# A change to a kernel

A Trainium2 kernel in Tile. Each change is traced through the code before it is run; then its result is given, and at the end why.

## The inputs

From the reference program:

~~~python
kernel_name = 'mk_conv_attn_hybrid_d2_conv_nhwc256_ae8ea6'
~~~

The reference program's inputs, by name, type and shape:

~~~text
x: float32 [4, 32, 96, 256]
L0_conv_t_in_w: float32 [1024, 256]
L0_conv_t_conv_w: float32 [512, 4]
L0_conv_t_conv_b: float32 [512]
L0_conv_t_xproj_w: float32 [48, 512]
L0_conv_t_dt_w: float32 [512, 16]
L0_conv_t_dt_b: float32 [512]
L0_conv_t_A_log: float32 [512, 16]
L0_conv_t_D: float32 [512]
L0_conv_t_out_w: float32 [256, 512]
L0_conv_d_in_w: float32 [1024, 256]
L0_conv_d_conv_w: float32 [512, 4]
L0_conv_d_conv_b: float32 [512]
L0_conv_d_xproj_w: float32 [48, 512]
L0_conv_d_dt_w: float32 [512, 16]
L0_conv_d_dt_b: float32 [512]
L0_conv_d_A_log: float32 [512, 16]
L0_conv_d_D: float32 [512]
L0_conv_d_out_w: float32 [256, 512]
L1_attn_Wt: float32 [256, 32]
L1_attn_Wx: float32 [256, 32]
L1_attn_bh: float32 [32]
L1_attn_Wa: float32 [32, 1]
L1_attn_ba: float32 [1]
L1_ffn_W_gat: float32 [256, 16]
L1_ffn_att_src: float32 [4, 4]
L1_ffn_att_dst: float32 [4, 4]
L1_ffn_b_gat: float32 [16]
L1_ffn_ln_gamma: float32 [16]
L1_ffn_ln_beta: float32 [16]
L1_ffn_W1: float32 [4, 256, 512]
L1_ffn_b1: float32 [4, 512]
L1_ffn_W2: float32 [4, 512, 256]
L1_ffn_b2: float32 [4, 256]
L1_ffn_edge_index: int32 [2, 1048576]
~~~

## The kernel

This version passes the check below. Parts that the changes do not touch are left out, as marked.

~~~python
from contextlib import ExitStack
import concourse.bass as bass
import concourse.tile as tile
from concourse import bass_isa, mybir
from concourse._compat import with_exitstack
F32 = mybir.dt.float32
I32 = mybir.dt.int32
AF = mybir.ActivationFunctionType
ALU = mybir.AluOpType
AX = mybir.AxisListType
PSUM = bass.MemoryType.PSUM
P = 128
B, NV, S, C = 4, 32, 96, 256
TOK = NV * S
M = B * TOK
NT = TOK // P
KC = C // P
DI, DS, DR, DCONV = 512, 16, 16, 4
EC = DI // P
GN_G = 32
T = 384
SG = 4
U_ATT = 32
R_ATT = P // U_ATT
JB = 512
NJ = TOK // JB
HEADS, NEXP, FF = 4, 4, 512
HF = HEADS * NEXP
NE = 1048576
ECH = 4
EW = NE // P // ECH
EU, EG = 64, 2
NH = M // P
SRC_BITS = 14
VALID = 1 << (2 * SRC_BITS)
ROW = HEADS + HF
def mamba_weights(nc, pool, w, name):
    t = {}
    def load(key, shape, ap):
        t[key] = pool.tile(shape, F32, tag=f"{name}_{key}", name=f"{name}_{key}")
        nc.sync.dma_start(t[key], ap)
    load("in", [P, KC, 2 * DI], w["in_wT"].rearrange("(k p) e -> p k e", p=P))
    load("conv", [P, EC, DCONV], w["conv_w"].rearrange("(c p) k -> p c k", p=P))
    load("convb", [P, EC], w["conv_b"])
    load("xproj", [P, EC, DR + 2 * DS], w["xproj_wT"].rearrange("(c p) f -> p c f", p=P))
    load("dt", [DR, DI], w["dt_wT"])
    load("dtb", [P, EC], w["dt_b"])
    load("A", [P, EC, DS], w["A_log"].rearrange("(c p) s -> p c s", p=P))
    load("D", [P, EC], w["D"])
    load("out", [P, EC, C], w["out_wT"].rearrange("(c p) d -> p c d", p=P))
    nc.scalar.activation(t["A"], t["A"], AF.Exp)
    nc.vector.tensor_scalar(t["A"], t["A"], -1.0, None, ALU.mult)
    return t
def mamba_block(nc, pools, w, ident, xin, L):
    wk, st, ps, ps_y = pools
    nseq = T // L
    xc = wk.tile([P, EC, T], F32, tag="xc", name="xc", bufs=2)
    zs = wk.tile([P, EC, T], F32, tag="zs", name="zs", bufs=2)
    for e in range(2 * EC):
        px = ps.tile([P, T], F32, tag="pp", name="px")
        for k in range(KC):
            nc.tensor.matmul(px, w["in"][:, k, e * P:(e + 1) * P], xin[:, k, :],
                             start=(k == 0), stop=(k == KC - 1))
        if e >= EC:
            nc.scalar.activation(zs[:, e - EC, :], px, AF.Silu)
            continue
        acc = xc[:, e, :]
        nc.scalar.activation(acc, px, AF.Identity, bias=w["convb"][:, e:e + 1],
                             scale=w["conv"][:, e, DCONV - 1:DCONV])
        a3 = acc.rearrange("p (q l) -> p q l", l=L)
        p3 = px.rearrange("p (q l) -> p q l", l=L)
        for j in range(1, DCONV):
            nc.vector.scalar_tensor_tensor(
                a3[:, :, j:], p3[:, :, :L - j], w["conv"][:, e, DCONV - 1 - j:DCONV - j],
                a3[:, :, j:], ALU.mult, ALU.add)
        nc.scalar.activation(acc, acc, AF.Silu)
    pd = ps.tile([P, T], F32, tag="pp", name="pd")
    NF = DR + 2 * DS
    for e in range(EC):
        nc.tensor.matmul(pd[:NF, :], w["xproj"][:, e, :], xc[:, e, :],
                         start=(e == 0), stop=(e == EC - 1))
    dbl = wk.tile([NF, T], F32, tag="dbl", name="dbl", bufs=2)
    nc.vector.tensor_copy(dbl, pd[:NF, :])
    dt = wk.tile([P, EC, T], F32, tag="dt", name="dt", bufs=2)
    for e in range(EC):
        pt = ps.tile([P, T], F32, tag="pp", name="pt")
        nc.tensor.matmul(pt, w["dt"][:, e * P:(e + 1) * P], dbl[:DR, :], start=True, stop=True)
        nc.vector.tensor_scalar(dt[:, e, :], pt, w["dtb"][:, e:e + 1], None, ALU.add)
    ua = st.tile([P, EC, T], F32, tag="dB", name="ua")
    ub = st.tile([P, EC, T], F32, tag="h", name="ub")
    nc.scalar.activation(ua, dt, AF.Abs)
    nc.scalar.activation(ua, ua, AF.Exp, scale=-1.0)
    nc.vector.tensor_scalar(ub, ua, 1.0, None, ALU.add)
    nc.vector.scalar_tensor_tensor(ua, ub, 1.0, ua, ALU.subtract, ALU.subtract)
    nc.scalar.activation(ub, ub, AF.Ln)
    nc.vector.tensor_tensor(ub, ub, ua, ALU.subtract)
    nc.vector.scalar_tensor_tensor(dt, dt, 0.0, ub, ALU.max, ALU.add)
    dtu = wk.tile([P, EC, T], F32, tag="dtu", name="dtu", bufs=1)
    nc.vector.tensor_tensor(dtu, dt, xc, ALU.mult)
    py = [ps_y.tile([P, T], F32, tag=f"py{e}", name=f"py{e}") for e in range(EC)]
    for g in range(DS // SG):
        bc = []
        for o, name in ((DR, "bB"), (DR + DS, "bC")):
            t = st.tile([P, SG, T], F32, tag=name, name=name)
            for s in range(SG):
                r = o + g * SG + s
                pb = ps.tile([P, T], F32, tag="pb", name="pb")
                nc.tensor.matmul(pb, ident[:NF, r:r + 1].to_broadcast([NF, P]), dbl,
                                 start=True, stop=True)
                nc.scalar.copy(t[:, s, :], pb)
            bc.append(t)
        for e in range(EC):
            dA = st.tile([P, SG, T], F32, tag="dA", name="dA")
            for s in range(SG):
                nc.scalar.activation(dA[:, s, :], dt[:, e, :], AF.Exp,
                                     scale=w["A"][:, e, g * SG + s:g * SG + s + 1])
            nc.gpsimd.memset(dA.rearrange("p s (q l) -> p (s q) l", l=L)[:, :, 0:1], 0.0)
            dB = st.tile([P, SG, T], F32, tag="dB", name="dB")
            mul = nc.gpsimd if e == EC - 1 else nc.vector
            mul.tensor_tensor(dB, bc[0], dtu[:, e, :].unsqueeze(1).to_broadcast([P, SG, T]),
                              ALU.mult)
            h = st.tile([P, SG, T], F32, tag="h", name="h")
            nc.vector.tensor_tensor_scan(
                h.rearrange("p s t -> p (s t)"), dA.rearrange("p s t -> p (s t)"),
                dB.rearrange("p s t -> p (s t)"), 0.0, ALU.mult, ALU.add)
            nc.vector.tensor_tensor(h, h, bc[1], ALU.mult)
            for s in range(SG):
                nc.tensor.matmul(py[e], ident, h[:, s, :], start=(g == 0 and s == 0),
                                 stop=(g == DS // SG - 1 and s == SG - 1))
    yv = wk.tile([P, EC, T], F32, tag="yv", name="yv", bufs=1)
    for e in range(EC):
        nc.vector.scalar_tensor_tensor(yv[:, e, :], xc[:, e, :], w["D"][:, e:e + 1], py[e],
                                       ALU.mult, ALU.add)
    nc.vector.tensor_tensor(yv, yv, zs, ALU.mult)
    return yv
def layer0(tc, ident, a, x1):
    nc = tc.nc
    with ExitStack() as ctx:
        const = ctx.enter_context(tc.tile_pool(name="l0c", bufs=1))
        xp = ctx.enter_context(tc.tile_pool(name="l0x", bufs=1))
        wk = ctx.enter_context(tc.tile_pool(name="l0w", bufs=1))
        st = ctx.enter_context(tc.tile_pool(name="l0s", bufs=2))
        ps = ctx.enter_context(tc.tile_pool(name="l0p", bufs=2, space=PSUM))
        ps_y = ctx.enter_context(tc.tile_pool(name="l0y", bufs=1, space=PSUM))
        pools = (wk, st, ps, ps_y)
        gavg = const.tile([P, P], F32, tag="gavg", name="gavg")
        nc.sync.dma_start(gavg, a["gavg"])
        eps = const.tile([P, 1], F32, tag="eps", name="eps")
        nc.vector.memset(eps, 1e-5)
        wt = mamba_weights(nc, const, a["t"], "t")
        wd = mamba_weights(nc, const, a["d"], "d")
        for b in range(B):
            xn = xp.tile([P, KC, TOK], F32, tag="xn", name="xn")
            NB = TOK // 512
            stats = wk.tile([P, KC, NB, 6], F32, tag="gst", name="gst")
            mv = wk.tile([P, KC, 2], F32, tag="gmv", name="gmv")
            for k in range(KC):
                nc.sync.dma_start(xn[:, k, :], a["xT"][k * P:(k + 1) * P, b, :])
                for i in range(NB):
                    nc.vector.bn_stats(stats[:, k, i, :], xn[:, k, i * 512:(i + 1) * 512])
                nc.vector.bn_aggr(mv[:, k, :], stats[:, k].rearrange("p n s -> p (n s)"))
            gm = wk.tile([P, KC], F32, tag="gm", name="gm")
            gv = wk.tile([P, KC], F32, tag="gv", name="gv")
            pg = ps.tile([P, T], F32, tag="pp", name="pg")
            nc.tensor.matmul(pg[:, :KC], gavg, mv[:, :, 0], start=True, stop=True)
            nc.vector.tensor_copy(gm, pg[:, :KC])
            nc.vector.tensor_tensor(gv, mv[:, :, 0], gm, ALU.subtract)
            nc.vector.tensor_tensor(gv, gv, gv, ALU.mult)
            nc.vector.tensor_tensor(gv, gv, mv[:, :, 1], ALU.add)
            pg2 = ps.tile([P, T], F32, tag="pp", name="pg2")
            nc.tensor.matmul(pg2[:, :KC], gavg, gv, start=True, stop=True)
            rs = wk.tile([P, KC], F32, tag="rs", name="rs")
            nc.scalar.activation(rs, pg2[:, :KC], AF.Sqrt, bias=eps)
            nc.vector.reciprocal(rs, rs)
            for k in range(KC):
                nc.vector.tensor_scalar(xn[:, k, :], xn[:, k, :], gm[:, k:k + 1], rs[:, k:k + 1],
                                        ALU.subtract, ALU.mult)
            xt = xp.tile([P, KC, S, NV], F32, tag="xt", name="xt")
            nv = T // S
            for i in range(TOK // T):
                yv = mamba_block(nc, pools, wt, ident, xn[:, :, i * T:(i + 1) * T], S)
                for k in range(KC):
                    po = ps.tile([P, T], F32, tag="pp", name="po")
                    for e in range(EC):
                        nc.tensor.matmul(po, wt["out"][:, e, k * P:(k + 1) * P], yv[:, e, :],
                                         start=(e == 0), stop=(e == EC - 1))
                    nc.scalar.copy(xt[:, k, :, i * nv:(i + 1) * nv].rearrange("p s v -> p v s"),
                                   po.rearrange("p (v s) -> p v s", s=S))
            ns = T // NV
            nq = P // NV
            xtf = xt.rearrange("p k s v -> p k (s v)")
            for i in range(TOK // T):
                xr = wk.tile([P, T // P, C], F32, tag="xr", name="xr", bufs=2)
                for q in range(T // P):
                    s0 = i * ns + q * nq
                    nc.sync.dma_start(xr[:, q, :],
                                      a["x"][b, :, s0:s0 + nq, :].rearrange("v s c -> s v c"))
                yv = mamba_block(nc, pools, wd, ident, xtf[:, :, i * T:(i + 1) * T], NV)
                for q in range(T // P):
                    s0 = i * ns + q * nq
                    po = ps.tile([P, T], F32, tag="pp", name="po2")
                    for e in range(EC):
                        nc.tensor.matmul(po[:, :C], yv[:, e, q * P:(q + 1) * P], wd["out"][:, e, :],
                                         start=(e == 0), stop=(e == EC - 1))
                    nc.vector.tensor_tensor(xr[:, q, :], xr[:, q, :], po[:, :C], ALU.add)
                    nc.sync.dma_start(x1[b, :, s0:s0 + nq, :].rearrange("v s c -> s v c"),
                                      xr[:, q, :])
def layer_norm_rows(nc, small, src, dst, eps):
    n = src.shape[1]
    stats = small.tile([P, n, 6], F32, tag="lst", name="lst")
    mv = small.tile([P, n, 2], F32, tag="lmv", name="lmv")
    rs = small.tile([P, n], F32, tag="lrs", name="lrs")
    for i in range(n):
        nc.vector.bn_stats(stats[:, i, :], src[:, i, :])
        nc.vector.bn_aggr(mv[:, i, :], stats[:, i, :])
    nc.scalar.activation(rs, mv[:, :, 1], AF.Sqrt, bias=eps)
    nc.vector.reciprocal(rs, rs)
    for i in range(n):
        nc.vector.tensor_scalar(dst[:, i, :], src[:, i, :], mv[:, i, 0:1], rs[:, i:i + 1],
                                ALU.subtract, ALU.mult)
def attention(tc, ident, a, x1, x2, xn2T, hall, adst):
    nc = tc.nc
    GQ = P // R_ATT
    with ExitStack() as ctx:
        const = ctx.enter_context(tc.tile_pool(name="atc", bufs=1))
        rows = ctx.enter_context(tc.tile_pool(name="atr", bufs=1))
        big = ctx.enter_context(tc.tile_pool(name="atb", bufs=9))
        one = ctx.enter_context(tc.tile_pool(name="ato", bufs=1))
        small = ctx.enter_context(tc.tile_pool(name="ats", bufs=2))
        ps_e = ctx.enter_context(tc.tile_pool(name="ate", bufs=1, space=PSUM))
        ps_t = ctx.enter_context(tc.tile_pool(name="att", bufs=1, space=PSUM))
        ps_v = ctx.enter_context(tc.tile_pool(name="atv", bufs=1, space=PSUM))
        def load(name, shape, ap):
            t = const.tile(shape, F32, tag=name, name=name)
            nc.sync.dma_start(t, ap)
            return t
        wt = load("wt_rep", [P, KC, P], a["wt_rep"].rearrange("(k p) m -> p k m", p=P))
        wx = load("wx_rep", [P, KC, P], a["wx_rep"].rearrange("(k p) m -> p k m", p=P))
        bh = load("bh_rep", [P, 1], a["bh_rep"])
        wa = load("wa_blk", [P, P // (4 * R_ATT), 32], a["wa_blk"])
        ba = load("ba_rep", [P, 1], a["ba_rep"])
        wg = load("wg", [P, KC, HF], a["W_gat"].rearrange("(k p) f -> p k f", p=P))
        asr = load("as_rep", [P, HF], a["as_rep"])
        adr = load("ad_rep", [P, HF], a["ad_rep"])
        eps = const.tile([P, 1], F32, tag="eps1", name="eps1")
        nc.vector.memset(eps, 1e-5)
        def transposed(rows_n):
            out = []
            for k in range(KC):
                t = big.tile([P, TOK], F32, tag="th", name=f"xT{k}")
                for q in range(NT // 4):
                    pt = ps_t.tile([P, JB], F32, tag="pt", name="pt")
                    for i in range(4):
                        nc.tensor.transpose(pt[:, i * P:(i + 1) * P],
                                            rows_n[:, q * 4 + i, k * P:(k + 1) * P], ident)
                    nc.any.tensor_copy(t[:, q * JB:(q + 1) * JB], pt)
                out.append(t)
            return out
        for b in range(B):
            xr = rows.tile([P, NT, C], F32, tag="xr", name="xr")
            src = x1[b].rearrange("v s c -> (v s) c").rearrange("(n p) c -> p n c", p=P)
            for q in range(4):
                n0, n1 = q * NT // 4, (q + 1) * NT // 4
                nc.sync.dma_start(xr[:, n0:n1, :], src[:, n0:n1, :])
            xn = rows.tile([P, NT, C], F32, tag="xnr", name="xnr")
            layer_norm_rows(nc, small, xr, xn, eps)
            xT = transposed(xn)
            krep = one.tile([P, TOK], F32, tag="krep", name="krep")
            qsel = one.tile([P, TOK // R_ATT], F32, tag="qsel", name="qsel")
            for j in range(NJ):
                cols = slice(j * JB, (j + 1) * JB)
                pq = ps_v.tile([P, JB], F32, tag="pv", name="pq")
                for k in range(KC):
                    nc.tensor.matmul(pq, wt[:, k, :], xT[k][:, cols], start=(k == 0),
                                     stop=(k == KC - 1))
                for r in range(R_ATT):
# ... lines 277 to 280 left out
                pk = ps_v.tile([P, JB], F32, tag="pv", name="pk")
                for k in range(KC):
                    nc.tensor.matmul(pk, wx[:, k, :], xT[k][:, cols], start=(k == 0),
                                     stop=(k == KC - 1))
                nc.vector.tensor_scalar(krep[:, cols], pk, bh, None, ALU.add)
            def scores(t, pe, k):
                th = []
                for cg in range(4):
                    tl = big.tile([P, TOK], F32, tag="th", name="th")
                    nc.scalar.activation(
                        tl, krep, AF.Tanh,
                        bias=qsel[:, t * GQ + cg * 8 + k:t * GQ + cg * 8 + k + 1])
                    th.append(tl)
                for j in range(NJ):
                    for cg in range(4):
                        nc.tensor.matmul(pe[cg * 32:(cg + 1) * 32, j, :], wa[:, k, :],
                                         th[cg][:, j * JB:(j + 1) * JB],
                                         start=(k == 0), stop=(k == 7))
            def softmax(pe):
                mx = small.tile([P, 1], F32, tag="mx", name="mx")
                nb = small.tile([P, 1], F32, tag="nb", name="nb")
                sm = small.tile([P, 1], F32, tag="sm", name="sm")
                nc.vector.tensor_reduce(mx, pe, AX.XY, ALU.max)
                nc.vector.tensor_tensor(mx, mx, ba, ALU.add)
                nc.vector.tensor_tensor(nb, ba, mx, ALU.subtract)
                pr = big.tile([P, TOK], F32, tag="th", name="pr")
                nc.scalar.activation(pr.rearrange("p (j x) -> p j x", x=JB), pe, AF.Exp, bias=nb,
                                     accum_out=sm)
                nc.vector.reciprocal(sm, sm)
                return pr, sm
            def weigh(pr, pT, q):
                pt = ps_t.tile([P, JB], F32, tag="pt", name="ptw")
                for i in range(4):
                    n = q * 4 + i
                    nc.tensor.transpose(pt[:, i * P:(i + 1) * P], pr[:, n * P:(n + 1) * P], ident)
                nc.vector.tensor_copy(pT[:, q * JB:(q + 1) * JB], pt)
            def values(t, pT, sm):
                pv = ps_v.tile([P, JB], F32, tag="pv", name="pv")
                for n in range(NT):
                    nc.tensor.matmul(pv[:, :C], pT[:, n * P:(n + 1) * P], xn[:, n, :],
                                     start=(n == 0), stop=(n == NT - 1))
                nc.vector.scalar_tensor_tensor(xr[:, t, :], pv[:, :C], sm, xr[:, t, :],
                                               ALU.mult, ALU.add)
            before = None
            for t in range(NT + 1):
                if t < NT:
                    pe = ps_e.tile([P, NJ, JB], F32, tag="pe", name="pe")
                for k in range(8):
                    if t < NT:
                        scores(t, pe, k)
                    if before is not None:
                        if k == 0:
                            pT = one.tile([P, TOK], F32, tag="pT", name="pT")
# ... lines 334 to 344 left out
            ph = ps_v.tile([P, JB], F32, tag="pv", name="ph")
# ... lines 346 to 351 left out
            tmp = one.tile([P, NT, HF], F32, tag="gtmp", name="gtmp")
# ... lines 353 to 358 left out
def pack_edges(tc, edges, packed, count):
# ... lines 360 to 363 left out
    with tc.tile_pool(name="pack", bufs=2) as p:
        def new(name, dtype=I32):
            return p.tile([P, EW], dtype, tag=name, name=name)
        for c in range(ECH):
# ... lines 368 to 386 left out
            for k in range(nbits):
                d = 1 << k
                mask = new("mask")
                nc.vector.tensor_scalar(mask, move, 31 - k, 31, shl, sar)
                def moved(x, to):
                    go, stay = new("go"), new("stay")
                    nc.vector.tensor_tensor(go, x, mask, ALU.bitwise_and)
                    nc.vector.tensor_tensor(stay, x, go, ALU.bitwise_xor)
                    nc.vector.tensor_tensor(to[:, :EW - d], stay[:, :EW - d], go[:, d:],
                                            ALU.bitwise_or)
                    nc.vector.tensor_scalar(to[:, EW - d:], stay[:, EW - d:], 0, None,
                                            ALU.bitwise_or)
                    return to
# ... lines 400 to 403 left out
def graph_gates(tc, a, hall, adst, tab_s, tab_d, gates):
    nc = tc.nc
    with ExitStack() as ctx:
        const = ctx.enter_context(tc.tile_pool(name="gc", bufs=1))
        def load(name, n):
            t = const.tile([P, n], F32, tag=name, name=name)
            nc.sync.dma_start(t, a[name])
            return t
        bg, lg, lb = load("bg_rep", HF), load("lg_rep", HF), load("lb_rep", HF)
        lanes = load("lanes", P)
        eps = const.tile([P, 1], F32, tag="eps2", name="eps2")
        nc.vector.memset(eps, 1e-5)
        top = const.tile([P, HEADS], F32, tag="top", name="top")
        topa = const.tile([P, HEADS], F32, tag="topa", name="topa")
        nc.vector.tensor_reduce(top, hall[:, :, 0:HEADS].rearrange("p n h -> p h n"), AX.X, ALU.max)
        nc.gpsimd.partition_all_reduce(topa, top, P, bass_isa.ReduceOp.max)
        def leaky(t):
            nc.vector.scalar_tensor_tensor(t, t, 0.2, t, ALU.mult, ALU.max)
        a_d, sh = adst[:, :, 0:HEADS], adst[:, :, HEADS:]
# ... lines 423 to 426 left out
        packed = const.tile([P, ECH, EW], I32, tag="packed", name="packed")
        count = const.tile([P, ECH], F32, tag="count", name="count")
        pack_edges(tc, a["edges"], packed, count)
        most = const.tile([P, ECH], F32, tag="most", name="most")
        nc.gpsimd.partition_all_reduce(most, count, P, bass_isa.ReduceOp.max)
        steps = const.tile([P, ECH], I32, tag="steps", name="steps")
        nc.vector.tensor_copy(steps, most)
        tiles = const.tile([P, NH], F32, tag="tiles", name="tiles")
        nc.vector.tensor_scalar(tiles, lanes[:, :NH], float(P), None, ALU.add)
        acc = const.tile([P, NH, ROW], F32, tag="acc", name="acc")
        def weighted(e, v, feats, n):
            nc.scalar.activation(v[:, :, HF:], e, AF.Exp)
            nc.vector.tensor_tensor(
                v[:, :, :HF].rearrange("p n (h x) -> p n h x", x=NEXP),
                feats.rearrange("p n (h x) -> p n h x", x=NEXP),
                v[:, :, HF:].unsqueeze(3).to_broadcast([P, n, HEADS, NEXP]), ALU.mult)
        es = const.tile([P, NH, HEADS], F32, tag="es", name="es")
# ... lines 444 to 447 left out
        with ExitStack() as lctx:
            p = lctx.enter_context(tc.tile_pool(name="gw", bufs=2))
            ps = lctx.enter_context(tc.tile_pool(name="gp", bufs=1, space=PSUM))
            NQ = NH // 4
            mask_s, mask_l = (1 << SRC_BITS) - 1, P - 1
            shr, band = ALU.logical_shift_right, ALU.bitwise_and
            for c in range(ECH):
                n = nc.values_load(steps[0:1, c:c + 1], min_val=0, max_val=EW)
                with tc.For_i(0, n, EU) as j:
                    pj = packed[:, c, bass.ds(j, EU)]
                    si = p.tile([P, EU], I32, tag="si", name="si")
                    di = p.tile([P, EU], I32, tag="di", name="di")
                    lh = p.tile([P, 2, EU], I32, tag="lh", name="lh")
                    lf = p.tile([P, 2, EU], F32, tag="lf", name="lf")
# ... lines 462 to 466 left out
                    pa = ps.tile([P, 4, JB], F32, tag="pa", name="pa")
                    for g in range(EU // EG):
                        cols = slice(g * EG, (g + 1) * EG)
                        gs = p.tile([P, EG, ROW], F32, tag="gs", name="gs", bufs=6)
                        gd = p.tile([P, EG, 2 * HEADS], F32, tag="gd", name="gd", bufs=6)
# ... lines 472 to 477 left out
                        e = p.tile([P, EG, HEADS], F32, tag="e", name="e")
                        v = p.tile([P, EG, ROW], F32, tag="v", name="v")
# ... lines 480 to 483 left out
                        ol = p.tile([P, EG, P], F32, tag="ol", name="ol")
                        oh = p.tile([P, EG, NH], F32, tag="oh", name="oh")
# ... lines 486 to 491 left out
                        rh = p.tile([P, EG, NH, ROW], F32, tag="rh", name="rh")
# ... lines 493 to 503 left out
        with tc.tile_pool(name="gf", bufs=1) as p:
            def new(name, shape):
                return p.tile(shape, F32, tag=name, name=name)
# ... lines 507 to 510 left out
            nc.vector.tensor_tensor(
                agg.rearrange("p n (h x) -> p n h x", x=NEXP),
                acc[:, :, :HF].rearrange("p n (h x) -> p n h x", x=NEXP),
                den.unsqueeze(3).to_broadcast([P, NH, HEADS, NEXP]), ALU.mult)
            def over_rows(t, row, op):
                nc.vector.tensor_tensor(t, t, row.unsqueeze(1).to_broadcast([P, NH, HF]), op)
            def over_features(t, col, op):
                nc.vector.tensor_tensor(t, t, col.unsqueeze(2).to_broadcast([P, NH, HF]), op)
            over_rows(agg, bg, ALU.add)
# ... lines 520 to 551 left out
def experts(tc, a, x2, xn2T, gates, out):
    nc = tc.nc
    FC = FF // P
    TB = 512
    NQ = TB // P
    with ExitStack() as ctx:
        const = ctx.enter_context(tc.tile_pool(name="fc", bufs=1))
        io = ctx.enter_context(tc.tile_pool(name="fi", bufs=2))
        hp = ctx.enter_context(tc.tile_pool(name="fh", bufs=2))
        ps_h = ctx.enter_context(tc.tile_pool(name="fp", bufs=4, space=PSUM))
        ps_o = ctx.enter_context(tc.tile_pool(name="fo", bufs=4, space=PSUM))
        w1 = const.tile([P, NEXP, KC, FF], F32, tag="w1", name="w1")
        w2 = const.tile([P, NEXP, FC, C], F32, tag="w2", name="w2")
# ... lines 565 to 567 left out
        b1 = const.tile([P, NEXP, FC], F32, tag="b1", name="b1")
        nc.sync.dma_start(b1, a["b1"])
        b2 = const.tile([P, NEXP, C], F32, tag="b2", name="b2")
        nc.sync.dma_start(b2, a["b2_rep"])
        for i in range(M // TB):
            rowsd = slice(i * TB, (i + 1) * TB)
            xt = io.tile([P, KC, TB], F32, tag="xt2", name="xt2")
            nc.sync.dma_start(xt, xn2T[:, :, rowsd].rearrange("k p m -> p k m"))
            y = io.tile([P, NQ, C], F32, tag="y", name="y")
            nc.sync.dma_start(y, x2[rowsd, :].rearrange("(n p) c -> p n c", p=P))
            for e in range(NEXP):
                h = hp.tile([P, FC, TB], F32, tag="h1", name="h1")
                for f in range(FC):
                    ph = ps_h.tile([P, TB], F32, tag="ph", name="ph")
# ... lines 582 to 585 left out
                for q in range(NQ):
                    po = ps_o.tile([P, TB], F32, tag="po", name="po3")
# ... lines 588 to 590 left out
                    o = io.tile([P, C], F32, tag="o", name="o", bufs=3)
# ... lines 592 to 597 left out
def hybrid_kernel(ctx, tc, a, out):
    nc = tc.nc
    dram = ctx.enter_context(tc.tile_pool(name="dram", bufs=1, space=bass.MemoryType.DRAM))
    x1 = dram.tile([B, NV, S, C], F32, tag="x1", name="x1")
    x2 = dram.tile([M, C], F32, tag="x2", name="x2")
    xn2T = dram.tile([KC, P, M], F32, tag="xn2T", name="xn2T")
    tab_s = dram.tile([M, ROW], F32, tag="tab_s", name="tab_s")
    tab_d = dram.tile([M, 2 * HEADS], F32, tag="tab_d", name="tab_d")
    keep = ctx.enter_context(tc.tile_pool(name="keep", bufs=1))
    ident = keep.tile([P, P], F32, tag="ident", name="ident")
    nc.sync.dma_start(ident, a["ident"])
    layer0(tc, ident, a, x1)
    keep2 = ctx.enter_context(tc.tile_pool(name="keep2", bufs=1))
    hall = keep2.tile([P, NH, ROW], F32, tag="hall", name="hall")
    adst = keep2.tile([P, NH, 2 * HEADS], F32, tag="adst", name="adst")
    gates = keep2.tile([P, NH, NEXP], F32, tag="gates", name="gates")
# ... lines 614 to 616 left out
def _layouts(inputs):
# ... lines 618 to 633 left out
    d["lanes"] = np.tile(np.arange(P, dtype=f), (P, 1))
    d["wt_rep"] = np.tile(g["L1_attn_Wt"], (1, R_ATT))
    d["wx_rep"] = np.tile(g["L1_attn_Wx"], (1, R_ATT))
    d["bh_rep"] = np.tile(g["L1_attn_bh"], R_ATT).reshape(P, 1)
    d["ba_rep"] = np.tile(g["L1_attn_ba"], P).reshape(P, 1)
# ... lines 639 to 645 left out
    for k, n in (("as_rep", "att_src"), ("ad_rep", "att_dst"), ("bg_rep", "b_gat"),
                 ("lg_rep", "ln_gamma"), ("lb_rep", "ln_beta")):
        d[k] = np.tile(g[p + n].reshape(1, HF), (P, 1))
    d["b1"] = g[p + "b1"].reshape(NEXP, FF // P, P).transpose(2, 0, 1)
    d["b2_rep"] = np.tile(g[p + "b2"][None], (P, 1, 1))
    d["edges"] = g[p + "edge_index"]
    return {k: np.ascontiguousarray(v) for k, v in d.items()}
def _arguments(ap):
    a = dict(ap)
    for m in "td":
        a[m] = {k[2:]: v for k, v in ap.items() if k.startswith(m + "_")}
    return a
def kernel(**inputs):
# ... lines 659 to 662 left out
    for name, v in _layouts(inputs).items():
        arrays[f"in_{name}"] = v
        ap[name] = nc.dram_tensor(f"in_{name}", v.shape, mybir.dt.from_np(v.dtype),
                                  kind="ExternalInput").ap()
    out = nc.dram_tensor("out_0", (M, C), F32, kind="ExternalOutput").ap()
# ... lines 668 to 672 left out
~~~

## The check

Each version is built for the chip and then run in the instruction-level simulator with its race detector on. The run must end, and the outputs must be finite and agree with the reference within bounds. A version can fail by a data race, a semaphore race, a deadlock, NaN or inf, wrong values, a read of memory that it has not written, or a refusal by the build. The simulator fills memory that was never written with NaN and refuses most reads of bytes that still belong to an earlier tile. Tile gives a tile its slot at its first write; tiles of one tag take their slots in the order in which the code first writes them, while other ready work may be reordered; a deadlock over slots is found when the kernel is built.

## Change 1, to the kernel above

~~~diff
--- before.py
+++ after.py
@@ -19,7 +19,10 @@
 EC = DI // P
 GN_G = 32
 T = 384
+NF = DR + 2 * DS
 SG = 4
+SP = 2
+EP = 2
 U_ATT = 32
 R_ATT = P // U_ATT
 JB = 512
@@ -37,12 +40,12 @@
 def mamba_weights(nc, pool, w, name):
     t = {}
     def load(key, shape, ap):
-        t[key] = pool.tile(shape, F32, tag=f"{name}_{key}", name=f"{name}_{key}")
+        t[key] = pool.tile(shape, F32, tag=f"w_{key}", name=f"{name}_{key}")
         nc.sync.dma_start(t[key], ap)
     load("in", [P, KC, 2 * DI], w["in_wT"].rearrange("(k p) e -> p k e", p=P))
     load("conv", [P, EC, DCONV], w["conv_w"].rearrange("(c p) k -> p c k", p=P))
     load("convb", [P, EC], w["conv_b"])
-    load("xproj", [P, EC, DR + 2 * DS], w["xproj_wT"].rearrange("(c p) f -> p c f", p=P))
+    load("xproj", [P, EC, NF], w["xproj_wT"].rearrange("(c p) f -> p c f", p=P))
     load("dt", [DR, DI], w["dt_wT"])
     load("dtb", [P, EC], w["dt_b"])
     load("A", [P, EC, DS], w["A_log"].rearrange("(c p) s -> p c s", p=P))
@@ -50,161 +53,223 @@
     load("out", [P, EC, C], w["out_wT"].rearrange("(c p) d -> p c d", p=P))
     nc.scalar.activation(t["A"], t["A"], AF.Exp)
     nc.vector.tensor_scalar(t["A"], t["A"], -1.0, None, ALU.mult)
+    nc.vector.tensor_scalar(t["xproj"], t["xproj"], 0.5, None, ALU.mult)
+    b = t["xproj"][:, :, DR:DR + DS]
+    nc.vector.tensor_scalar(b, b, 0.5, None, ALU.mult)
+    nc.vector.tensor_scalar(t["D"], t["D"], 0.5, None, ALU.mult)
+    nc.vector.tensor_scalar(t["out"], t["out"], 0.5, None, ALU.mult)
     return t
-def mamba_block(nc, pools, w, ident, xin, L):
-    wk, st, ps, ps_y = pools
-    nseq = T // L
-    xc = wk.tile([P, EC, T], F32, tag="xc", name="xc", bufs=2)
-    zs = wk.tile([P, EC, T], F32, tag="zs", name="zs", bufs=2)
-    for e in range(2 * EC):
+def mamba_front(nc, m, w, blk, L):
+    wk, ps = m["wk"], m["ps"]
+    x = blk["x"]
+    dt = wk.tile([P, EC, T], F32, tag="dt", name="dt", bufs=2)
+    blk["dt"], blk["xc"] = dt, []
+    for e in range(EC):
         px = ps.tile([P, T], F32, tag="pp", name="px")
         for k in range(KC):
-            nc.tensor.matmul(px, w["in"][:, k, e * P:(e + 1) * P], xin[:, k, :],
+            nc.tensor.matmul(px, w["in"][:, k, e * P:(e + 1) * P], x(k),
                              start=(k == 0), stop=(k == KC - 1))
-        if e >= EC:
-            nc.scalar.activation(zs[:, e - EC, :], px, AF.Silu)
-            continue
-        acc = xc[:, e, :]
-        nc.scalar.activation(acc, px, AF.Identity, bias=w["convb"][:, e:e + 1],
-                             scale=w["conv"][:, e, DCONV - 1:DCONV])
+        acc = wk.tile([P, T], F32, tag="acc", name="acc", bufs=2)
+        nc.vector.tensor_scalar(acc, px, w["conv"][:, e, DCONV - 1:DCONV],
+                                w["convb"][:, e:e + 1], ALU.mult, ALU.add)
         a3 = acc.rearrange("p (q l) -> p q l", l=L)
         p3 = px.rearrange("p (q l) -> p q l", l=L)
         for j in range(1, DCONV):
             nc.vector.scalar_tensor_tensor(
                 a3[:, :, j:], p3[:, :, :L - j], w["conv"][:, e, DCONV - 1 - j:DCONV - j],
                 a3[:, :, j:], ALU.mult, ALU.add)
-        nc.scalar.activation(acc, acc, AF.Silu)
+        yield
+        xc = wk.tile([P, T], F32, tag="xc", name="xc", bufs=2 * EC)
+        nc.scalar.activation(xc, acc, AF.Tanh, scale=0.5)
+        nc.vector.scalar_tensor_tensor(xc, xc, 1.0, acc, ALU.add, ALU.mult)
+        blk["xc"].append(xc)
+        yield
     pd = ps.tile([P, T], F32, tag="pp", name="pd")
-    NF = DR + 2 * DS
     for e in range(EC):
-        nc.tensor.matmul(pd[:NF, :], w["xproj"][:, e, :], xc[:, e, :],
+        nc.tensor.matmul(pd[:NF, :], w["xproj"][:, e, :], blk["xc"][e],
                          start=(e == 0), stop=(e == EC - 1))
-    dbl = wk.tile([NF, T], F32, tag="dbl", name="dbl", bufs=2)
-    nc.vector.tensor_copy(dbl, pd[:NF, :])
-    dt = wk.tile([P, EC, T], F32, tag="dt", name="dt", bufs=2)
+    dbl = wk.tile([NF, T], F32, tag="dbl", name="dbl", bufs=1)
+    nc.scalar.copy(dbl, pd[:NF, :])
+    blk["bc"] = m["dram"].tile([2 * DS, T], F32, tag="bc", name="bc", bufs=3)
+    nc.sync.dma_start(blk["bc"], dbl[DR:, :])
+    yield
     for e in range(EC):
         pt = ps.tile([P, T], F32, tag="pp", name="pt")
         nc.tensor.matmul(pt, w["dt"][:, e * P:(e + 1) * P], dbl[:DR, :], start=True, stop=True)
         nc.vector.tensor_scalar(dt[:, e, :], pt, w["dtb"][:, e:e + 1], None, ALU.add)
-    ua = st.tile([P, EC, T], F32, tag="dB", name="ua")
-    ub = st.tile([P, EC, T], F32, tag="h", name="ub")
+        yield
+    ua = m["st"].tile([P, EC, T], F32, tag="dB", name="ua")
+    ub = m["st"].tile([P, EC, T], F32, tag="dB", name="ub")
     nc.scalar.activation(ua, dt, AF.Abs)
     nc.scalar.activation(ua, ua, AF.Exp, scale=-1.0)
     nc.vector.tensor_scalar(ub, ua, 1.0, None, ALU.add)
     nc.vector.scalar_tensor_tensor(ua, ub, 1.0, ua, ALU.subtract, ALU.subtract)
+    yield
     nc.scalar.activation(ub, ub, AF.Ln)
     nc.vector.tensor_tensor(ub, ub, ua, ALU.subtract)
     nc.vector.scalar_tensor_tensor(dt, dt, 0.0, ub, ALU.max, ALU.add)
-    dtu = wk.tile([P, EC, T], F32, tag="dtu", name="dtu", bufs=1)
-    nc.vector.tensor_tensor(dtu, dt, xc, ALU.mult)
-    py = [ps_y.tile([P, T], F32, tag=f"py{e}", name=f"py{e}") for e in range(EC)]
-    for g in range(DS // SG):
-        bc = []
-        for o, name in ((DR, "bB"), (DR + DS, "bC")):
-            t = st.tile([P, SG, T], F32, tag=name, name=name)
-            for s in range(SG):
-                r = o + g * SG + s
-                pb = ps.tile([P, T], F32, tag="pb", name="pb")
-                nc.tensor.matmul(pb, ident[:NF, r:r + 1].to_broadcast([NF, P]), dbl,
-                                 start=True, stop=True)
-                nc.scalar.copy(t[:, s, :], pb)
-            bc.append(t)
-        for e in range(EC):
-            dA = st.tile([P, SG, T], F32, tag="dA", name="dA")
-            for s in range(SG):
-                nc.scalar.activation(dA[:, s, :], dt[:, e, :], AF.Exp,
-                                     scale=w["A"][:, e, g * SG + s:g * SG + s + 1])
-            nc.gpsimd.memset(dA.rearrange("p s (q l) -> p (s q) l", l=L)[:, :, 0:1], 0.0)
-            dB = st.tile([P, SG, T], F32, tag="dB", name="dB")
-            mul = nc.gpsimd if e == EC - 1 else nc.vector
-            mul.tensor_tensor(dB, bc[0], dtu[:, e, :].unsqueeze(1).to_broadcast([P, SG, T]),
-                              ALU.mult)
-            h = st.tile([P, SG, T], F32, tag="h", name="h")
-            nc.vector.tensor_tensor_scan(
-                h.rearrange("p s t -> p (s t)"), dA.rearrange("p s t -> p (s t)"),
-                dB.rearrange("p s t -> p (s t)"), 0.0, ALU.mult, ALU.add)
-            nc.vector.tensor_tensor(h, h, bc[1], ALU.mult)
-            for s in range(SG):
-                nc.tensor.matmul(py[e], ident, h[:, s, :], start=(g == 0 and s == 0),
-                                 stop=(g == DS // SG - 1 and s == SG - 1))
-    yv = wk.tile([P, EC, T], F32, tag="yv", name="yv", bufs=1)
-    for e in range(EC):
-        nc.vector.scalar_tensor_tensor(yv[:, e, :], xc[:, e, :], w["D"][:, e:e + 1], py[e],
-                                       ALU.mult, ALU.add)
-    nc.vector.tensor_tensor(yv, yv, zs, ALU.mult)
-    return yv
+    yield
+def mamba_back(nc, m, w, ident, blk, L, step):
+    wk, st, ps = m["wk"], m["st"], m["ps"]
+    x, dt = blk["x"], blk["dt"]
+    out = []
+    for e0 in range(0, EC, EP):
+        es = range(e0, e0 + EP)
+        py, dtu, zs = {}, {}, {}
+        for e in es:
+            py[e] = m["ps_y"].tile([P, T], F32, tag=f"py{e - e0}", name="py")
+            dtu[e] = wk.tile([P, T], F32, tag="dtu", name="dtu", bufs=2)
+            nc.gpsimd.tensor_tensor(dtu[e], dt[:, e, :], blk["xc"][e], ALU.mult)
+        for g in range(DS // SG):
+            bc = []
+            for o, name in ((0, "bB"), (DS, "bC")):
+                t = st.tile([P, SG, T], F32, tag=name, name=name)
+                row = blk["bc"][o + g * SG:o + (g + 1) * SG, :]
+                nc.sync.dma_start(t, row.unsqueeze(0).to_broadcast([P, SG, T]))
+                bc.append(t)
+            for e in es:
+                dB = st.tile([P, SG, T], F32, tag="dB", name="dB")
+                nc.gpsimd.tensor_tensor(dB, bc[0], dtu[e].unsqueeze(1).to_broadcast([P, SG, T]),
+                                        ALU.mult)
+                for s0 in range(0, SG, SP):
+                    dA = m["dA"][m["turn"] % 2]
+                    m["turn"] += 1
+                    for s in range(SP):
+                        i = g * SG + s0 + s
+                        nc.scalar.activation(
+                            dA[:, s * T:(s + 1) * T].rearrange("p (q l) -> p q l", l=L)[:, :, 1:],
+                            dt[:, e, :].rearrange("p (q l) -> p q l", l=L)[:, :, 1:],
+                            AF.Exp, scale=w["A"][:, e, i:i + 1])
+                    h = st.tile([P, SP, T], F32, tag="h", name="h", bufs=3)
+                    nc.vector.tensor_tensor_scan(
+                        h.rearrange("p s t -> p (s t)"), dA[:, :SP * T],
+                        dB[:, s0:s0 + SP, :].rearrange("p s t -> p (s t)"), 0.0,
+                        ALU.mult, ALU.add)
+                    nc.vector.tensor_tensor(h, h, bc[1][:, s0:s0 + SP, :], ALU.mult)
+                    for s in range(SP):
+                        i = g * SG + s0 + s
+                        nc.tensor.matmul(py[e], ident, h[:, s, :], start=(i == 0),
+                                         stop=(i == DS - 1))
+                step()
+        for e in es:
+            pz = ps.tile([P, T], F32, tag="pp", name="pz")
+            for k in range(KC):
+                nc.tensor.matmul(pz, w["in"][:, k, DI + e * P:DI + (e + 1) * P], x(k),
+                                 start=(k == 0), stop=(k == KC - 1))
+            zs = wk.tile([P, T], F32, tag="zs", name="zs", bufs=2)
+            nc.scalar.activation(zs, pz, AF.Tanh, scale=0.5)
+            nc.vector.scalar_tensor_tensor(zs, zs, 1.0, pz, ALU.add, ALU.mult)
+            yv = wk.tile([P, T], F32, tag="yv", name="yv", bufs=EC + 1)
+            nc.vector.scalar_tensor_tensor(yv, blk["xc"][e], w["D"][:, e:e + 1], py[e],
+                                           ALU.mult, ALU.add)
+            nc.vector.tensor_tensor(yv, yv, zs, ALU.mult)
+            out.append(yv)
+    return out
 def layer0(tc, ident, a, x1):
     nc = tc.nc
     with ExitStack() as ctx:
         const = ctx.enter_context(tc.tile_pool(name="l0c", bufs=1))
-        xp = ctx.enter_context(tc.tile_pool(name="l0x", bufs=1))
         wk = ctx.enter_context(tc.tile_pool(name="l0w", bufs=1))
         st = ctx.enter_context(tc.tile_pool(name="l0s", bufs=2))
         ps = ctx.enter_context(tc.tile_pool(name="l0p", bufs=2, space=PSUM))
         ps_y = ctx.enter_context(tc.tile_pool(name="l0y", bufs=1, space=PSUM))
-        pools = (wk, st, ps, ps_y)
+        ps_a = ctx.enter_context(tc.tile_pool(name="l0a", bufs=1, space=PSUM))
+        dram = ctx.enter_context(tc.tile_pool(name="l0d", bufs=1, space=bass.MemoryType.DRAM))
+        m = {"wk": wk, "st": st, "ps": ps, "ps_y": ps_y, "dram": dram, "turn": 0}
+        m["dA"] = [ps_a.tile([P, -(-SP * T // 512) * 512], F32, tag=f"dA{i}", name=f"dA{i}") for i in range(2)]
         gavg = const.tile([P, P], F32, tag="gavg", name="gavg")
         nc.sync.dma_start(gavg, a["gavg"])
         eps = const.tile([P, 1], F32, tag="eps", name="eps")
         nc.vector.memset(eps, 1e-5)
-        wt = mamba_weights(nc, const, a["t"], "t")
-        wd = mamba_weights(nc, const, a["d"], "d")
+        gm = const.tile([P, KC, B], F32, tag="gm", name="gm")
+        gr = const.tile([P, KC, B], F32, tag="gr", name="gr")
+        HB = TOK // 2
+        NB = HB // 512
         for b in range(B):
-            xn = xp.tile([P, KC, TOK], F32, tag="xn", name="xn")
-            NB = TOK // 512
-            stats = wk.tile([P, KC, NB, 6], F32, tag="gst", name="gst")
             mv = wk.tile([P, KC, 2], F32, tag="gmv", name="gmv")
+            gv = wk.tile([P, KC], F32, tag="gv", name="gv")
             for k in range(KC):
-                nc.sync.dma_start(xn[:, k, :], a["xT"][k * P:(k + 1) * P, b, :])
-                for i in range(NB):
-                    nc.vector.bn_stats(stats[:, k, i, :], xn[:, k, i * 512:(i + 1) * 512])
-                nc.vector.bn_aggr(mv[:, k, :], stats[:, k].rearrange("p n s -> p (n s)"))
-            gm = wk.tile([P, KC], F32, tag="gm", name="gm")
-            gv = wk.tile([P, KC], F32, tag="gv", name="gv")
+                stats = wk.tile([P, 2, NB, 6], F32, tag="gst", name="gst")
+                for i in range(2):
+                    xs = st.tile([P, SG * T], F32, tag="dB", name="xs")
+                    nc.sync.dma_start(xs, a["xT"][k * P:(k + 1) * P, b, i * HB:(i + 1) * HB])
+                    for j in range(NB):
+                        nc.vector.bn_stats(stats[:, i, j, :], xs[:, j * 512:(j + 1) * 512])
+                nc.vector.bn_aggr(mv[:, k, :], stats.rearrange("p i n s -> p (i n s)"))
             pg = ps.tile([P, T], F32, tag="pp", name="pg")
             nc.tensor.matmul(pg[:, :KC], gavg, mv[:, :, 0], start=True, stop=True)
-            nc.vector.tensor_copy(gm, pg[:, :KC])
-            nc.vector.tensor_tensor(gv, mv[:, :, 0], gm, ALU.subtract)
+            nc.vector.tensor_copy(gm[:, :, b], pg[:, :KC])
+            nc.vector.tensor_tensor(gv, mv[:, :, 0], gm[:, :, b], ALU.subtract)
             nc.vector.tensor_tensor(gv, gv, gv, ALU.mult)
             nc.vector.tensor_tensor(gv, gv, mv[:, :, 1], ALU.add)
             pg2 = ps.tile([P, T], F32, tag="pp", name="pg2")
             nc.tensor.matmul(pg2[:, :KC], gavg, gv, start=True, stop=True)
-            rs = wk.tile([P, KC], F32, tag="rs", name="rs")
-            nc.scalar.activation(rs, pg2[:, :KC], AF.Sqrt, bias=eps)
-            nc.vector.reciprocal(rs, rs)
-            for k in range(KC):
-                nc.vector.tensor_scalar(xn[:, k, :], xn[:, k, :], gm[:, k:k + 1], rs[:, k:k + 1],
-                                        ALU.subtract, ALU.mult)
-            xt = xp.tile([P, KC, S, NV], F32, tag="xt", name="xt")
-            nv = T // S
-            for i in range(TOK // T):
-                yv = mamba_block(nc, pools, wt, ident, xn[:, :, i * T:(i + 1) * T], S)
+            nc.scalar.activation(gr[:, :, b], pg2[:, :KC], AF.Sqrt, bias=eps)
+        nc.vector.reciprocal(gr, gr)
+        ns, nv, nq = T // NV, T // S, P // NV
+        NBLK = TOK // T
+        xt = [dram.tile([KC, P, NV, S], F32, tag="xt", name="xt", bufs=2) for _ in range(B)]
+        weights = {}
+        def begin(b, way, i):
+            blk = {"b": b, "way": way, "i": i, "L": S if way == "t" else NV}
+            if i == 0:
+                weights[way] = mamba_weights(nc, const, a[way], way)
+                for t in m["dA"]:
+                    nc.vector.memset(
+                        t[:, :SP * T].rearrange("p (q l) -> p q l", l=blk["L"])[:, :, 0:1], 0.0)
+            xin = wk.tile([P, KC, T], F32, tag="xin", name="xin", bufs=3)
+            blk["w"] = weights[way]
+            if way == "t":
+                for k in range(KC):
+                    nc.sync.dma_start(xin[:, k, :], a["xT"][k * P:(k + 1) * P, b, i * T:(i + 1) * T])
+                    nc.vector.tensor_scalar(xin[:, k, :], xin[:, k, :], gm[:, k, b:b + 1],
+                                            gr[:, k, b:b + 1], ALU.subtract, ALU.mult)
+                blk["x"] = lambda k: xin[:, k, :]
+            else:
+                for k in range(KC):
+                    nc.sync.dma_start(xin[:, k, :].rearrange("p (v s) -> p v s", s=ns),
+                                      xt[b][k, :, :, i * ns:(i + 1) * ns])
+                blk["x"] = lambda k: xin[:, k, :].rearrange("p (v s) -> p s v", s=ns)
+            yield blk
+            yield from mamba_front(nc, m, blk["w"], blk, blk["L"])
+        def end(blk, yv):
+            b, i, w = blk["b"], blk["i"], blk["w"]
+            if blk["way"] == "t":
                 for k in range(KC):
                     po = ps.tile([P, T], F32, tag="pp", name="po")
                     for e in range(EC):
-                        nc.tensor.matmul(po, wt["out"][:, e, k * P:(k + 1) * P], yv[:, e, :],
+                        nc.tensor.matmul(po, w["out"][:, e, k * P:(k + 1) * P], yv[e],
                                          start=(e == 0), stop=(e == EC - 1))
-                    nc.scalar.copy(xt[:, k, :, i * nv:(i + 1) * nv].rearrange("p s v -> p v s"),
-                                   po.rearrange("p (v s) -> p v s", s=S))
-            ns = T // NV
-            nq = P // NV
-            xtf = xt.rearrange("p k s v -> p k (s v)")
-            for i in range(TOK // T):
-                xr = wk.tile([P, T // P, C], F32, tag="xr", name="xr", bufs=2)
-                for q in range(T // P):
-                    s0 = i * ns + q * nq
-                    nc.sync.dma_start(xr[:, q, :],
-                                      a["x"][b, :, s0:s0 + nq, :].rearrange("v s c -> s v c"))
-                yv = mamba_block(nc, pools, wd, ident, xtf[:, :, i * T:(i + 1) * T], NV)
-                for q in range(T // P):
-                    s0 = i * ns + q * nq
-                    po = ps.tile([P, T], F32, tag="pp", name="po2")
-                    for e in range(EC):
-                        nc.tensor.matmul(po[:, :C], yv[:, e, q * P:(q + 1) * P], wd["out"][:, e, :],
-                                         start=(e == 0), stop=(e == EC - 1))
-                    nc.vector.tensor_tensor(xr[:, q, :], xr[:, q, :], po[:, :C], ALU.add)
-                    nc.sync.dma_start(x1[b, :, s0:s0 + nq, :].rearrange("v s c -> s v c"),
-                                      xr[:, q, :])
+                    xo = wk.tile([P, T], F32, tag="xo", name="xo", bufs=2)
+                    nc.scalar.copy(xo, po)
+                    nc.sync.dma_start(xt[b][k, :, i * nv:(i + 1) * nv, :],
+                                      xo.rearrange("p (v s) -> p v s", s=S))
+                return
+            for q in range(T // P):
+                s0 = i * ns + q * nq
+                xr = wk.tile([P, C], F32, tag="xr", name="xr", bufs=3)
+                nc.sync.dma_start(xr, a["x"][b, :, s0:s0 + nq, :].rearrange("v s c -> s v c"))
+                po = ps.tile([P, T], F32, tag="pp", name="po2")
+                for e in range(EC):
+                    nc.tensor.matmul(po[:, :C], yv[e][:, q * P:(q + 1) * P], w["out"][:, e, :],
+                                     start=(e == 0), stop=(e == EC - 1))
+                nc.vector.tensor_tensor(xr, xr, po[:, :C], ALU.add)
+                nc.sync.dma_start(x1[b, :, s0:s0 + nq, :].rearrange("v s c -> s v c"), xr)
+        order = [(b, way, i) for b in range(B) for way in "td" for i in range(NBLK)]
+        ahead = None
+        for n, key in enumerate(order):
+            if ahead is None:
+                ahead = begin(*key)
+                blk = next(ahead)
+            for _ in ahead:
+                pass
+            now, ahead = blk, None
+            if n + 1 < len(order) and (key[1], order[n + 1][1]) != ("t", "d"):
+                ahead = begin(*order[n + 1])
+                blk = next(ahead)
+            yv = mamba_back(nc, m, now["w"], ident, now, now["L"],
+                            lambda: next(ahead, None) if ahead is not None else None)
+            end(now, yv)
 def layer_norm_rows(nc, small, src, dst, eps):
     n = src.shape[1]
     stats = small.tile([P, n, 6], F32, tag="lst", name="lst")
~~~

### Trace

1. The diff, hunk by hunk.
   - Constants: `NF`, `SP = 2`, `EP = 2` are added.
   - `mamba_weights`: tag `f"{name}_{key}"` becomes `f"w_{key}"`. `xproj`, its B columns, `D` and `out` are scaled by 0.5.
   - `mamba_front`: a generator; PSUM tag `pp`, SBUF tags `acc`, `xc` (8 bufs), `dbl`, `dt`, and `dB` for `ua`/`ub`; DRAM tag `bc` (3).
   - `mamba_back`: broadcast DMAs into `bB`/`bC`, `dA` in PSUM, scan, `py0`/`py1`, `pz` in tag `pp`, `yv` (5), and calls of `step()`.
   - `layer0`: pools `l0a` and `l0d`, norm statistics streamed through tag `dB`, `xt` in DRAM, `begin`, `end` and the `order` loop.

2. Scaling. `xc = (tanh(acc/2)+1)*acc` is twice silu. The dt and C rows of `xproj` are halved once, the B rows twice, because `dtu` also carries the factor 2. `D` at 0.5 cancels `xc`; `out` at 0.5 cancels the doubled `zs`. The product is unchanged.

3. PSUM space. `pp` takes 2 banks, `py0` and `py1` take 2, and each `dA` is `-(-768 // 512) * 512 = 1024` fp32, hence 4096 bytes or 2 banks, 4 for both. The total is 8 of 8, which fits. `dA[:, 384:768]` spans a bank edge, but only ScalarE and VectorE address it that way. The one-bank output limit the Trainium skill states concerns a matmul, and every matmul output here is at most 384 fp32.

4. Operand legality. GpSimd takes `dt`, `xc`, `bc[0]`, `dtu` and `dB`, all SBUF. The scan reads `dA` from PSUM and `dB` from SBUF. `yv` reads only `py[e]` from PSUM, and `zs` only `pz`. The rule of at most one PSUM tensor input on VectorE, from the Trainium skill's PSUM page, holds in each. DMAs touch only SBUF and DRAM.

5. Are the reset columns of `dA` always zero at the scan? The activation writes `[:, :, 1:]`; `begin` memsets column 0 of each group when `i == 0`. From t to d the memset at stride 32 follows the last t back. From d to t the memset at stride 96 is traced before the last d back, but 0, 96, 192 and so on are also multiples of 32 and that back never writes them. Columns 32 and 64 are later rewritten by the t activations. The values hold, and all columns are written before a read.

6. Slots of `dB`, 2 of them. `ua` and `ub` are written in one step, then a yield, then back's next `dB` needs `ua` released. The last reader of `ua` is `tensor_tensor(ub, ub, ua, ...)` in the next step, which needs only `ub` after `Ln`. That chain does not need back's new `dB`, so the slot is freed. `xs` uses 1536 fp32, the same size as `dB`.

7. Other slots. `xc` has 8 for two blocks of four; `dt` has 2 for two blocks. `yv` has 5 against 4 held until `end`. No cycle within one way.

8. The weight tags. `const` has `bufs=1`, and the tag is now `w_in`, `w_A`, `w_out` and so on for both ways, so each has one slot. `weights[way] = mamba_weights(...)` runs at every `i == 0`, making a new tile each time. Which old accesses are traced after a new load? The look-ahead condition is `(key[1], order[n + 1][1]) != ("t", "d")`. With `TOK // T = 8` blocks per way, the order is t0..t7, d0..d7 for b=0, then t0 for b=1.

9. Trip n=0: key t0, next t1; `begin(0,"t",1)` loads no weights because `i` is 1. Trip n=7: key t7, next d0, excluded; `ahead` stays `None`, back and `end` of t7 are traced first, and trip n=8 loads the d weights afterwards. The single slot is safe at that passage.

10. Trip n=15: key (0, d, 7), next (1, t, 0). The pair is ("d", "t"), which differs from ("t", "d"), so `ahead = begin(1,"t",0)` runs, and `next(ahead)` executes `mamba_weights` up to `yield blk`. The new `w_in` load is thus traced before `mamba_back(..., now["w"], ...)`, while `now["w"]` still names the d tiles. That back later reads `w["A"]`, `w["in"]`, `w["D"]`, and `end` reads `w["out"]`.

11. Does this merely delay the load? A tile's release depends on all its accessors, so the load of the new `w_in` waits until every pz matmul of d7 is done. Independent work may go first, so the load alone is no cycle. The question is whether pz needs anything behind that load.

12. It does, through tag `pp`. In d7's back with `e0=0`, `step()` is called 4 × 2 = 8 times before the first `pz`. The first call resumes the generator into `mamba_front`, whose first act is `px = ps.tile(..., tag="pp")` with a matmul on the new `w["in"]`. Eight steps produce all four `px` tiles (two yields per `e`). Only then is `pz` traced, in the same tag `pp` with 2 slots. Tiles of one tag are first written in code order, so `pz` cannot be written before `px`.

13. The circle: `pz` of d7 waits for `px` of t0 to be written first; `px` waits for the new `w_in`; the new `w_in` waits for the old `w_in` to be released; that release waits for the matmuls into `pz`, which read the old `w_in`. No other order of ready work breaks it. Even without the tag order, `xin` and the load go on alone, but `px` cannot.

14. Second circle at the same place: `acc` and `pp` positions aside, the new `w_conv` loads may finish early, since d7's front was drained by `for _ in ahead: pass`. Only `in`, `A`, `D` and `out` are still needed by the back and `end`, and `in` suffices for the deadlock. The transition occurs for b = 0, 1 and 2, since `B = 4`.

15. Remaining places. The d rhs `xin ... "p (v s) -> p s v"` is a 3-D view of 384 elements against a 2-D output; whether the builder takes it is not shown, and the counts agree. The omitted lines of attention and later stages are not decisive.

16. Weighing: values, PSUM space and dA zeros hold. The d-to-t look-ahead meets a slot cycle on every schedule, which the build should find. The expected failure is a deadlock over the `w_in` and `pp` slots.

Verdict before the run: it deadlocks (chance of passing: 4 in 100).

### Result

The version deadlocked.

~~~text
DeadlockException: Deadlock detected!
Tile t_in_6913 (needed by I-6914, InstDMACopy from kernel.py::44) is waiting for a slot of tag 'w_in' of pool 'l0c' (bufs=1); all of that tag's slots are held by d_in_3722.
Tile t_A_6925 (needed by I-6926, InstDMACopy from kernel.py::44) is waiting for a slot of tag 'w_A' of pool 'l0c' (bufs=1); all of that tag's slots are held by d_A_3734.
Tile t_D_6927 (needed by I-6928, InstDMACopy from kernel.py::44) is waiting for a slot of tag 'w_D' of pool 'l0c' (bufs=1); all of that tag's slots are held by d_D_3736.
Tile t_out_6929 (needed by I-6930, InstDMACopy from kernel.py::44) is waiting for a slot of tag 'w_out' of pool 'l0c' (bufs=1); all of that tag's slots are held by d_out_3738.
Tile d_convb_10762 (needed by I-10763, InstDMACopy from kernel.py::44) is waiting for a slot of tag 'w_convb' of pool 'l0c' (bufs=1); all of that tag's slots are held by t_convb_6917.
Tile d_conv_10760 (needed by I-10761, InstDMACopy from kernel.py::44) is waiting for a slot of tag 'w_conv' of pool 'l0c' (bufs=1); all of that tag's slots are held by t_conv_6915.
Tile d_xproj_10764 (needed by I-10765, InstDMACopy from kernel.py::44) is waiting for a slot of tag 'w_xproj' of pool 'l0c' (bufs=1); all of that tag's slots are held by t_xproj_6919.
Tile d_dt_10766 (needed by I-10767, InstDMACopy from kernel.py::44) is waiting for a slot of tag 'w_dt' of pool 'l0c' (bufs=1); all of that tag's slots are held by t_dt_6921.
Tile d_dtb_10768 (needed by I-10769, InstDMACopy from kernel.py::44) is waiting for a slot of tag 'w_dtb' of pool 'l0c' (bufs=1); all of that tag's slots are held by t_dtb_6923.
Tile xin_7814 (needed by I-7815, InstDMACopy from kernel.py::224) is waiting for a slot of tag 'xin' (without tag= or offset=, a tile's tag is its name) of pool 'l0w' (bufs=3); all of that tag's slots are held by xin_6472, xin_6939, xin_7382.
[cut]
~~~

## Why change 1 failed

Another version passed the same check. Against the failing version:

~~~diff
--- before.py
+++ after.py
@@ -40,7 +40,7 @@
 def mamba_weights(nc, pool, w, name):
     t = {}
     def load(key, shape, ap):
-        t[key] = pool.tile(shape, F32, tag=f"w_{key}", name=f"{name}_{key}")
+        t[key] = pool.tile(shape, F32, tag=f"{name}_{key}", name=f"{name}_{key}")
         nc.sync.dma_start(t[key], ap)
     load("in", [P, KC, 2 * DI], w["in_wT"].rearrange("(k p) e -> p k e", p=P))
     load("conv", [P, EC, DCONV], w["conv_w"].rearrange("(c p) k -> p c k", p=P))
@@ -98,8 +98,8 @@
         nc.tensor.matmul(pt, w["dt"][:, e * P:(e + 1) * P], dbl[:DR, :], start=True, stop=True)
         nc.vector.tensor_scalar(dt[:, e, :], pt, w["dtb"][:, e:e + 1], None, ALU.add)
         yield
-    ua = m["st"].tile([P, EC, T], F32, tag="dB", name="ua")
-    ub = m["st"].tile([P, EC, T], F32, tag="dB", name="ub")
+    ua = wk.tile([P, EC, T], F32, tag="ua", name="ua")
+    ub = wk.tile([P, EC, T], F32, tag="ub", name="ub")
     nc.scalar.activation(ua, dt, AF.Abs)
     nc.scalar.activation(ua, ua, AF.Exp, scale=-1.0)
     nc.vector.tensor_scalar(ub, ua, 1.0, None, ALU.add)
@@ -209,11 +209,10 @@
         ns, nv, nq = T // NV, T // S, P // NV
         NBLK = TOK // T
         xt = [dram.tile([KC, P, NV, S], F32, tag="xt", name="xt", bufs=2) for _ in range(B)]
-        weights = {}
+        weights = {way: mamba_weights(nc, const, a[way], way) for way in "td"}
         def begin(b, way, i):
             blk = {"b": b, "way": way, "i": i, "L": S if way == "t" else NV}
             if i == 0:
-                weights[way] = mamba_weights(nc, const, a[way], way)
                 for t in m["dA"]:
                     nc.vector.memset(
                         t[:, :SP * T].rearrange("p (q l) -> p q l", l=blk["L"])[:, :, 0:1], 0.0)
~~~

At the passage from `d` block 7 to the next `t` block, the test `(key[1], order[n + 1][1]) != ("t", "d")` lets `begin` run early. With `i == 0` it calls `mamba_weights`, whose tag `f"w_{key}"` is shared by both ways in pool `l0c` with `bufs=1`. So t_in_6913 needs the slot held by d_in_3722, which block d7's `mamba_back` still reads for `pz`.

The cycle is likely this one. `step()` is called eight times before d7's first `pz`, and those calls trace four `px` tiles of tag `pp`, all reading the new `w["in"]`. Tiles of one tag are first written in code order, so `pz` stands behind `px`. `px` waits for t_in_6913, that waits for d_in_3722 to be released, and that release waits for `pz`. The message names the `w_in` holder; the `pp` leg follows from the code. The deciding rule, that a slot is freed only after its tile's last accessor, is Tile's; the message shows the single slot and its holder.

Tag `f"{name}_{key}"` gives each way its own slot, and the `weights` dictionary filled before `begin`, with the reload removed, means no weight tile is ever replaced. That removes the fault that the message names. The diff also gives `ua` and `ub` tags of their own; no printed line of the message names a `dB` slot.

On a chip. The build stops while the instructions are being ordered, so no program exists and nothing reaches a chip.

The trace in hindsight. The forecast was right. Steps 10 to 13 decided it. The message confirms `w_in`, `w_A`, `w_D` and `w_out` held by d tiles, and step 14's early `w_conv` load, since t_conv_6915 already holds its slot.

Step 13 ends falsely: "Even without the tag order ... but `px` cannot". Without that order `pz` could be written first, d_in_3722 released, and `px` would follow. Step 14 announces a "Second circle" but describes none; it only repeats that `in` suffices.

Step 15's doubt about the `"p (v s) -> p s v"` operand is settled: the passing version keeps that line.

To carry over. When two weight sets are put under one single-slot tag and work is traced ahead, check at each switch whether tiles of the old block that still read the old set come, in some shared tag's write order, behind tiles that need the new set.
